# A change to a kernel

A Trainium2 kernel in raw Bass. Each change is traced through the code before it is run; then its result is given, and at the end why.

## The inputs

The reference program's inputs, by name, type and shape:

~~~text
L0_attn_x: float32 [16, 256, 128]
L0_attn_W_qkv: float32 [3072, 128]
L0_attn_b_qkv: float32 [3072]
L0_attn_W_o: float32 [128, 1024]
L0_attn_b_o: float32 [128]
L0_ffn_w_gate: int32 [384, 128]
L0_ffn_w_up: int32 [384, 128]
L0_ffn_w_down: int32 [128, 384]
L1_attn_W_qkv: float32 [128, 384]
L1_attn_b_qkv: float32 [384]
L1_attn_W_out: float32 [128, 128]
L1_attn_b_out: float32 [128]
L1_ffn_w_gate: int32 [384, 128]
L1_ffn_w_up: int32 [384, 128]
L1_ffn_w_down: int32 [128, 384]
L2_attn_Wq: float32 [128, 128]
L2_attn_Wk: float32 [128, 128]
L2_attn_Wv: float32 [128, 128]
L2_ffn_router_w: float32 [128, 4]
L2_ffn_router_b: float32 [4]
L2_ffn_wq: float32 [4, 128, 128]
L2_ffn_bq: float32 [4, 128]
L2_ffn_wk: float32 [4, 128, 128]
L2_ffn_bk: float32 [4, 128]
L2_ffn_wv: float32 [4, 128, 128]
L2_ffn_bv: float32 [4, 128]
L2_ffn_wo: float32 [4, 128, 128]
L2_ffn_bo: float32 [4, 128]
L3_attn_qkv_w: float32 [128, 384]
L3_attn_qkv_b: float32 [384]
L3_attn_out_w: float32 [128, 128]
L3_attn_out_b: float32 [128]
L3_ffn_k0: bool [256, 512]
L3_ffn_k1: bool [512, 512]
L3_ffn_k2: bool [512, 128]
L3_ffn_s0: float32 []
L3_ffn_s1: float32 []
L3_ffn_s2: float32 []
~~~

## The kernel

This version passes the check below. Parts that the changes do not touch are left out, as marked.

~~~python
from contextlib import ExitStack
import numpy as np
import concourse.bass as bass
from concourse import mybir
F32 = mybir.dt.float32
BF16 = mybir.dt.bfloat16
I32 = mybir.dt.int32
U8 = mybir.dt.uint8
ALU = mybir.AluOpType
ACT = mybir.ActivationFunctionType
AX_X = mybir.AxisListType.X
P = 128
D = 128
BATCHES = 16
SEQ = 256
# ... lines 16 to 18 left out
HEADS = 16
HD = 8
SLOT = 32
PAIRS = HEADS // 2
GROUP_ROWS = 64
MASK_ROW = 48
MAX_ROW = 49
ZERO_ROW = 51
LEAD = 4
EXPERTS = 4
# ... lines 29 to 32 left out
FREQS = D // 2 + 1
# ... lines 34 to 37 left out
class Plan:
    def __init__(self, jobs, weights, unroll, first, rounds, drain, misc_uses=()):
        self.jobs, self.weights, self.unroll, self.first = jobs, weights, unroll, first
        self.rounds, self.drain, self.misc_uses = rounds, drain, misc_uses
# ... lines 42 to 45 left out
        self.wq, self.wk, self.wv, self.wo, self.bq, self.bk, self.bqk, self.bv, self.bo = wq, wk, wv, wo, bq, bk, bqk, bv, bo
        self.bo_parts, self.wq2, self.wk2, self.rot_bias, self.tables = bo_parts, wq2, wk2, rot_bias, tables
        self.router, self.router_b, self.exp_scale, self.ones_value = router, router_b, exp_scale, ones_value
# ... lines 49 to 53 left out
def stage(nc, ctx, name):
    held = []
    def sem(n):
        held.append(ctx.enter_context(nc.semaphore(f"{name}_{n}")))
        return held[-1]
    def sb(n, shape, dt=F32):
        return ctx.enter_context(nc.sbuf_tensor(f"{name}_{n}", shape, dt))
# ... lines 61 to 76 left out
def batch_stats(dve, m, b):
    for t in range(2):
        last = dve.bn_stats(m.stats2[:, b, t, :], m.x32[:, b, t, :])
    return last
def group_stats(dve, m, g):
    for k in range(4):
        last = dve.bn_stats(m.stats4[:, g, k, :], m.x4[:, g, k, :])
# ... lines 84 to 86 left out
        sem, sb, begin = stage(nc, ctx, name)
# ... lines 88 to 92 left out
        mean, dif, var, root, rstd, tmp, guarded, shift = (small[:, k, :] for k in range(8))
        stats_done, dve_step, guarded_ready, root_ready = sem("stats_done"), sem("dve_step"), sem("guarded_ready"), sem("root_ready")
# ... lines 95 to 167 left out
        self.plan, self.at = plan, at
        self.turns = turns
        self.past = turns * plan.unroll if turns is not None else 0
    def has(self, off):
        return 0 <= self.at + off < self.plan.jobs
    def known(self, off, least=0):
        return self.at + off >= least
    def n(self, off, per=1, plus=0):
        return self.past * per + ((self.at + off) * per + plus)
    def parity(self, off):
        return (self.at + off) % 2
    def quarter(self, off):
        return (self.at + off) % 4
    def expert(self, off):
        return (self.at + off) % self.plan.weights
    def batch(self, off):
        b = (self.at + off) // self.plan.weights
        return b if self.turns is None else self.turns * (self.plan.unroll // self.plan.weights) + b
# ... lines 186 to 189 left out
        step = self.at + off - uses[mine][1]
# ... lines 191 to 194 left out
def wait_alone(engine, sem, value, passed):
    engine.wait_ge(sem, value)
    engine.sem_inc(passed, 1)
def pipeline(engine, plan, step):
    for at in range(-LEAD, plan.first):
        step(Step(plan, at, None))
    with engine.Fori(0, plan.rounds) as turns:
        for u in range(plan.unroll):
            step(Step(plan, plan.first + u, turns))
    for at in range(plan.first + plan.rounds * plan.unroll, plan.jobs + plan.drain):
# ... lines 205 to 212 stand in the diff
        projections = 2 if rotary else 1
        raw = sb("raw", [P, projections, 2, SEQ])
        turned = sb("turned", [P, 2, SEQ]) if rotary else None
        rest = sb("rest", [P, 2, SEQ])
        parts = sb("parts", [P, 2, 3, SEQ], BF16)
# ... lines 218 to 226 stand in the diff
        yT = sb("yT", [P, SEQ])
        psS = [ctx.enter_context(nc.psum_tensor(f"{name}_psS{k}", [P, 512], F32)) for k in range(2)]
        psT = [ctx.enter_context(nc.psum_tensor(f"{name}_psT{k}", [P, 512], F32)) for k in range(2)]
        psO = [ctx.enter_context(nc.psum_tensor(f"{name}_psO{k}", [P, 512], F32)) for k in range(2)]
        shared = [ctx.enter_context(nc.psum_tensor(f"{name}_shared{k}", [P, 512], F32)) for k in range(2)]
        scratch = nc.dram_tensor(f"{name}_scratch", (2, 2, 3, P, SEQ), BF16, kind="Internal").ap()
        stats_done = sem("stats_done")
        ones_set, mask_cleared, tokens_ready = sem("ones_set"), sem("mask_cleared"), sem("tokens_ready")
        sp_passed, pool_passed = sem("sp_passed"), sem("pool_passed")
        misc_full = [sem("misc_full0"), sem("misc_full1")]
        misc_taken = [sem("misc_taken0"), sem("misc_taken1")]
        turned_ready, raw_ready, high_ready = sem("turned_ready"), sem("raw_ready"), sem("high_ready")
        rest_ready, middle_ready = sem("rest_ready"), sem("middle_ready")
# ... lines 240 to 251 stand in the diff
        def wait_taken_alone(engine, s, kind, off, passed):
            bank, count = s.use(kind, off)
            wait_alone(engine, misc_taken[bank], count, passed)
        def wait_full(engine, s, kind, off):
            bank, count = s.use(kind, off)
            engine.wait_ge(misc_full[bank], count)
            return shared[bank], misc_taken[bank]
        block = begin()
        @block.sync
        def _(sp):
# ... lines 262 to 304 stand in the diff
            pe.wait_ge(ones_set, 1)
            if clear_mask:
                pe.wait_ge(mask_cleared, 32)
            def fill(s, kind, off):
                bank, count = s.use(kind, off)
                if s.turns is not None or count > 1:
                    pe.wait_ge(misc_taken[bank], count - 1)
                return shared[bank], misc_full[bank]
            def project_qk(s, kind, wq, wk):
                pe.wait_ge(tokens_ready, s.n(3, 1, 1))
                ps, full = fill(s, kind, 3)
                xc = xcur[:, s.quarter(3), :]
# ... lines 317 to 395 stand in the diff
                    mm = pe.matmul(ps[:, t * D:(t + 1) * D], yT[:, t * P:(t + 1) * P], w.wo[:, e, :], start=False, stop=True)
                mm.then_inc(full, 1)
# ... lines 398 to 423 stand in the diff
            def copy_qk(s, kind, which):
                ps, taken = wait_full(act, s, kind, 3)
                if which == 0 and s.known(3, 1):
                    if rotary:
# ... lines 428 to 430 left out
                e = s.expert(3)
                for k in range(2):
                    bias = w.rot_bias[:, 2 * which + k:2 * which + k + 1] if rotary else (w.bq, w.bk)[k][:, e:e + 1]
# ... lines 434 to 476 stand in the diff
            for i in range(2):
                last = dve.memset(values[:, :, :, 8 * i:8 * i + 8, 9 * i + HD:9 * i + HD + 1], w.ones_value)
# ... lines 479 to 518 stand in the diff
                                                     scalar=m.gate[:, b, t, e:e + 1], in1=m.x32[:, b, t, :],
                                                     op0=ALU.mult, op1=ALU.add)
                else:
# ... lines 522 to 541 stand in the diff
            def tokens(s):
                if s.known(4, 4):
                    wait_taken_alone(pool, s, "v", 0, pool_passed)
                pool.tensor_copy(xcur[:, s.quarter(4), :], m.xT16[:, s.batch(4), :]).then_inc(tokens_ready, 1)
# ... lines 546 to 554 left out
            def split(s):
# ... lines 556 to 561 left out
                if s.known(3, 1):
                    wait_alone(pool, parts_saved, s.n(3, 16), pool_passed)
                pool.tensor_copy(parts[:, :, 0, :], whole).then_inc(high_ready, 1)
                wait_alone(pool, high_ready, s.n(3, 1, 1), pool_passed)
                pool.tensor_tensor(rest[:, :, :], whole, parts[:, :, 0, :], ALU.subtract).then_inc(rest_ready, 1)
                wait_alone(pool, rest_ready, s.n(3, 1, 1), pool_passed)
# ... lines 568 to 593 stand in the diff
    plan = Plan(jobs=jobs, weights=L0_PAIRS, unroll=L0_PAIRS, first=L0_PAIRS + 2,
                           rounds=BATCHES - 2, drain=2)
    with ExitStack() as ctx:
# ... lines 597 to 603 stand in the diff
        negmax = sb("negmax", [P, 2, 4])
        sums = sb("sums", [P, 2, 4])
        rsum = sb("rsum", [P, 2, 4])
        zT = sb("zT", [P, 2, SEQ])
# ... lines 608 to 614 stand in the diff
        pv_ready, zT_ready, out_done, x_updated = sem("pv_ready"), sem("zT_ready"), sem("out_done"), sem("x_updated")
        out_step, pool_passed, stats_done = sem("out_step"), sem("pool_passed"), sem("stats_done")
        block = begin()
        @block.sync
        def _(sp):
            for dst, src in m.later_loads:
# ... lines 621 to 627 stand in the diff
                        wait_alone(pool, v_projected, s.n(2), pool_passed)
                    pool.tensor_copy(xcur[:, :], m.xT16[:, s.batch(2), :]).then_inc(tokens_ready, 1)
                if s.has(-1):
                    wait_alone(pool, rsum_ready, s.n(-1, 1, 1), pool_passed)
                    if s.known(-1, 2):
                        wait_alone(pool, pv_ready, s.n(-1, 1, -1), pool_passed)
                    pool.tensor_tensor(vr[:, s.parity(-1), :, :], v[:, s.parity(-1), :, :],
                                       rsum[:, s.parity(-1), :].unsqueeze(2).to_broadcast([P, 4, L0_HD]), ALU.mult).then_inc(vr_ready, 1)
# ... lines 636 to 655 stand in the diff
                    pe.wait_ge(tokens_ready, s.batch(1) + 1)
                if s.known(1, 1):
                    pe.wait_ge(q_ready, s.n(1))
                    pe.wait_ge(k_ready, s.n(1))
                pe.matmul(psQ[:, 0:SEQ], w.wq[:, p * P:(p + 1) * P], xcur[:, :], start=True, stop=True)
                pe.matmul(psQ[:, SEQ:512], w.wk[:, p * P:(p + 1) * P], xcur[:, :], start=True, stop=True).then_inc(qk_projected, 1)
                if s.known(1, 1):
                    pe.wait_ge(v_ready, s.n(1))
                for t in range(2):
                    mm = pe.matmul(psV[:, t * P:(t + 1) * P], xcur[:, t * P:(t + 1) * P], w.wv[:, p * P:(p + 1) * P], start=True, stop=True)
                mm.then_inc(v_projected, 1)
            def prob_values(s):
                b = s.parity(-1)
                pe.wait_ge(vr_ready, s.n(-1, 1, 1))
                if s.known(-1, 1):
                    pe.wait_ge(zT_ready, s.n(-1))
                for h in range(2):
                    pe.matmul(psZ[64 * h:64 * h + 64, P:SEQ], vr[:, b, 2 * h + 1, :], probs[:, b, h, SEQ:384], start=True, stop=False,
                              tile_position=(0, 64 * h), skip_group_check=True)
                for h in range(2):
                    mm = pe.matmul(psZ[64 * h:64 * h + 64, 0:SEQ], vr[:, b, 2 * h, :], probs[:, b, h, 0:SEQ], start=False, stop=True,
                                   tile_position=(0, 64 * h), skip_group_check=True)
                mm.then_inc(pv_ready, 1)
            def project_out(s):
# ... lines 680 to 683 left out
                for t in range(2):
                    mm = pe.matmul(psX[:, t * D:(t + 1) * D], zT[:, b, t * P:(t + 1) * P], w.wo[:, p, :],
                                   start=(p == 0 and t == 0), stop=False, skip_group_check=True)
                mm.then_inc(out_step, 1)
                if p == L0_PAIRS - 1:
                    for t in range(2):
                        mm = pe.matmul(psX[:, t * D:(t + 1) * D], m.ones[:, :], w.bo[:, :], start=False, stop=True, skip_group_check=True)
# ... lines 691 to 701 stand in the diff
                    prob_values(s)
# ... lines 703 to 716 stand in the diff
                        act.wait_ge(negmax_ready, s.n(0, 2, h + 1))
                        if h == 0 and s.known(0, 2):
                            act.wait_ge(pv_ready, s.n(0, 1, -1))
                        act.activation(probs[:, a, h, 0:SEQ], psS[a][h][:, 0:SEQ], ACT.Exp, bias=negmax[:, a, 2 * h:2 * h + 1],
# ... lines 721 to 723 left out
                if s.has(-1):
                    act.wait_ge(pv_ready, s.n(-1, 1, 1))
                    if s.known(-1, 2):
                        act.wait_ge(out_step, s.n(-1, 1, -1))
                    act.activation(zT[:, s.parity(-1), :], psZ[:, 0:SEQ], ACT.Copy).then_inc(zT_ready, 1)
# ... lines 729 to 735 stand in the diff
                    a = s.parity(0)
                    for h in range(2):
                        dve.wait_ge(scores_ready, s.n(0, 2, h + 1))
                        if s.known(0, 2):
                            dve.wait_ge(exp_done, s.n(0, 2, h - 3))
# ... lines 741 to 752 left out
                if s.has(-2) and s.expert(-2) == L0_PAIRS - 1:
                    b = s.batch(-2)
                    dve.wait_ge(out_done, b + 1)
                    dve.tensor_tensor(m.x16[:, b, :], psX[:, 0:SEQ], m.x16[:, b, :], ALU.add).then_inc(x_updated, 1)
                    dve.wait_ge(x_updated, b + 1)
# ... lines 758 to 768 stand in the diff
                dve.tensor_tensor(v[:, c, :, :].rearrange("p (h t) d -> p t h d", h=2),
                                  psV[:, 0:SEQ].rearrange("p (t h d) -> p t h d", t=2, h=2),
                                  w.bv[:, p * P:(p + 1) * P].rearrange("p (h d) -> p h d", h=2).unsqueeze(1).to_broadcast([P, 2, 2, L0_HD]),
                                  ALU.add).then_inc(v_ready, 1)
            pipeline(dve, plan, step)
def swiglu(nc, m, name, w):
    with ExitStack() as ctx:
        sem, sb, begin = stage(nc, ctx, name)
        silu = sb("silu", [P, 2, 512])
        hidden = sb("hidden", [P, 2, HCH, 512])
        pb = lambda n: ctx.enter_context(nc.psum_tensor(f"{name}_{n}", [P, 512], F32))
# ... lines 780 to 782 left out
        stats_done = sem("stats_done")
        block = begin()
        plan = Plan(jobs=GROUPS, weights=1, unroll=2, first=2, rounds=(GROUPS - 3) // 2, drain=1)
# ... lines 786 to 810 left out
            def step(s):
                if s.has(0):
                    for c in range(HCH):
                        act.wait_ge(projected, s.n(0, HCH, c + 1))
                        if s.known(0, 1) or c >= 2:
                            act.wait_ge(hidden_ready, s.n(0, HCH, c - 1))
                        b = bank(s, c)
                        act.activation(silu[:, b, :], gate[b][:, :], ACT.Silu).then_inc(silu_ready, 1)
# ... lines 819 to 837 left out
def sign_mlp(nc, m, w):
    CH = FF3 // P
    with ExitStack() as ctx:
        sem, sb, begin = stage(nc, ctx, "mlp")
        h0 = sb("h0", [P, 2, CH, 512])
        h1 = sb("h1", [P, CH, 512])
        pb = lambda n: ctx.enter_context(nc.psum_tensor(f"mlp_{n}", [P, 512], F32))
# ... lines 845 to 847 left out
        plan = Plan(jobs=GROUPS, weights=1, unroll=2, first=2, rounds=(GROUPS - 4) // 2, drain=1)
# ... lines 849 to 877 left out
            def step(s):
                for c in range(CH):
                    if s.has(1):
                        act.wait_ge(p0, s.n(1, CH, c + 1))
                        if c == 0 and s.known(1, 2):
                            act.wait_ge(p1, s.n(1, CH, -CH))
                        act.activation(h0[:, s.parity(1), c, :], banks0[c % 2][:, :], ACT.Relu, scale=w.s[:, 0:1]).then_inc(h0_ready, 1)
# ... lines 885 to 887 left out
            def step(s):
                for c in range(CH):
                    if c == 2 and s.has(-1):
                        g = s.batch(-1)
                        dve.wait_ge(out_ready, s.n(-1, 1, 1))
                        dve.scalar_tensor_tensor(out=m.xg[:, g, :], in0=out[s.parity(-1)][:, :], scalar=w.s[:, 2:3], in1=m.xg[:, g, :],
                                                 op0=ALU.mult, op1=ALU.add).then_inc(x_updated, 1)
                    if s.has(0):
                        dve.wait_ge(p1, s.n(0, CH, c + 1))
                        if c == 0 and s.known(0, 1):
                            dve.wait_ge(out_ready, s.n(0))
                        dve.tensor_scalar(h1[:, c, :], banks1[c % 2][:, :], w.s[:, 1:2], 0.0, ALU.mult, ALU.max).then_inc(h1_ready, 1)
            pipeline(dve, plan, step)
def fourier_attention(nc, m, w):
    F2 = 2 * FREQS
    with ExitStack() as ctx:
        sem, sb, begin = stage(nc, ctx, "fft")
        xcur = sb("xcur", [P, 2, SEQ])
# ... lines 906 to 913 left out
        qT = sb("qT", [FREQS, 2, SEQ])
# ... lines 915 to 918 left out
        pb = lambda n: ctx.enter_context(nc.psum_tensor(f"fft_{n}", [P, 512], F32))
        psP, psQ, psC, psX = [pb("psP0"), pb("psP1")], pb("psQ"), pb("psC"), pb("psX")
        tokens_ready, projected, kqv_ready, dve_step, power_ready, size_ready = (
            sem("tokens_ready"), sem("projected"), sem("kqv_ready"), sem("dve_step"), sem("power_ready"), sem("size_ready"))
# ... lines 923 to 925 left out
        pool_passed, across_ready, stats_done = sem("pool_passed"), sem("across_ready"), sem("stats_done")
        block = begin()
        plan = Plan(jobs=BATCHES, weights=1, unroll=2, first=3, rounds=(BATCHES - 6) // 2, drain=0)
# ... lines 929 to 933 left out
            def step(s):
                if s.has(3):
                    if s.known(3, 2):
                        wait_alone(pool, projected, s.n(1, 1, 1), pool_passed)
                    pool.tensor_copy(xcur[:, s.parity(3), :], m.xT16[:, s.batch(3), :]).then_inc(tokens_ready, 1)
# ... lines 939 to 1059 left out
        sem, sb, begin = stage(nc, ctx, "router")
# ... lines 1061 to 1072 left out
        psT = ctx.enter_context(nc.psum_tensor("router_psT", [P, 512], F32))
# ... lines 1074 to 1159 left out
        rows = []
# ... lines 1161 to 1163 left out
        for row in rows:
            sp.dma_start(row, m.ones_bf[:, 0:4 * PAIRS * SEQ // P]).then_inc(rows_set, 16)
        sp.wait_ge(rows_set, 16 * len(rows))
def load(nc, m, a):
    W = Weights
    ctx = m.ctx
    sb = lambda n, s, dt=F32: ctx.enter_context(nc.sbuf_tensor(n, s, dt))
# ... lines 1171 to 1178 left out
    m.identity, m.identity_bf, m.ones = sb("identity", [P, P]), sb("identity_bf", [P, P], BF16), sb("ones", [P, P])
    m.causal, m.upto = sb("causal", [P, P], BF16), sb("upto", [P, SEQ])
# ... lines 1181 to 1184 left out
    m.mask_dram = nc.dram_tensor("mask_dram", (BATCHES, EXPERTS, SEQ), BF16, kind="Internal").ap()
    m.stackq, m.stackk = sb("stackq", [P, 4, PAIRS, SEQ], BF16), sb("stackk", [P, 4, PAIRS, SEQ], BF16)
    m.ones_bf = sb("ones_bf", [P, P], BF16)
    m.values = sb("values", [P, 2, 2, HEADS, SLOT])
    loads = []
    def held(name, shape, src, dt=F32):
        t = sb(name, shape, dt)
        full = t[tuple(slice(None) for _ in shape)]
# ... lines 1193 to 1199 left out
    rows, row_loads = [], []
# ... lines 1201 to 1204 left out
    l0_loads = len(loads)
# ... lines 1206 to 1230 left out
    m.l0_loaded, m.rest_loaded = ctx.enter_context(nc.semaphore("l0_loaded")), ctx.enter_context(nc.semaphore("rest_loaded"))
    m.l0_loads = 16 * (l0_loads + 1)
# ... lines 1233 to 1235 left out
        sem, _, begin = stage(nc, inner, "load")
# ... lines 1237 to 1267 left out
    def prepare():
        with ExitStack() as inner:
            sem, _, begin = stage(nc, inner, "prepare")
            made, folded, split_step = sem("made"), sem("folded"), sem("split_step")
            psF = inner.enter_context(nc.psum_tensor("prepare_psF", [P, 512], F32))
# ... lines 1273 to 1346 left out
    scale = np.array([np.float32(HD ** -0.5), 1.0])
# ... lines 1348 to 1403 left out
~~~

## The check

Each version is built for the chip and then run in the instruction-level simulator with its race detector on. The run must end, and the outputs must be finite and agree with the reference within bounds. A version can fail by a data race, a semaphore race, a deadlock, NaN or inf, wrong values, a read of memory that it has not written, or a refusal by the build. The simulator fills memory that was never written with NaN and refuses most reads of bytes that still belong to an earlier tile.

## Change 1, to the kernel above

~~~diff
--- before.py
+++ after.py
@@ -205,8 +205,8 @@
         step(Step(plan, at, None))
 def attention8(nc, m, name, w, weights=1, rotary=False, masked=False, clear_mask=False):
     jobs, unroll, first = BATCHES * weights, 4, 4
-    plan = Plan(jobs, weights, unroll, first, rounds=(jobs - LEAD - first) // unroll, drain=1)
-    plan.misc_uses = [("m1", 0), ("o", -1), ("v", 1), ("y", -1), ("qk", 3)] + ([("qk2", 3)] if rotary else []) + [("m0", 1), ("out", -1)]
+    plan = Plan(jobs, weights, unroll, first, rounds=(jobs - LEAD - first) // unroll, drain=2)
+    plan.misc_uses = [("qk", 3)] + ([("qk2", 3)] if rotary else []) + [("o", -2), ("m", 0), ("y", -2), ("out", -2), ("v", 0)]
     with ExitStack() as ctx:
         sem, sb, begin = stage(nc, ctx, name)
         xcur = sb("xcur", [P, 4, SEQ])
@@ -218,9 +218,9 @@
         stackq, stackk, values = m.stackq, m.stackk, m.values
         probs = sb("probs", [P, HEADS, 2 * SEQ])
         rowmax = sb("rowmax", [P, 2, HEADS, 2])
-        maxdif = sb("maxdif", [P, 2, 2, 8])
-        negmax = sb("negmax", [P, 2, 2, 2, 2, 4], BF16)
-        negmaxT = sb("negmaxT", [16, 2, SEQ], BF16)
+        maxdif = sb("maxdif", [P, 2, HEADS])
+        negmax = sb("negmax", [P, 2, 2, 2, PAIRS], BF16)
+        negmaxT = sb("negmaxT", [2 * HEADS, SEQ], BF16)
         oT = sb("oT", [P, 2, SEQ])
         rden = sb("rden", [P, 2, 2, 8])
         y = sb("y", [P, 2, D])
@@ -240,12 +240,14 @@
         parts_ready, parts_saved, stack_ready = sem("parts_ready"), sem("parts_saved"), sem("stack_ready")
         scores_ready, max_done = sem("scores_ready"), sem("max_done")
         negmax_step, negmax_ready = sem("negmax_step"), sem("negmax_ready")
-        maxrow_ready = [sem("maxrow_ready0"), sem("maxrow_ready1")]
+        maxrow_ready = sem("maxrow_ready")
         shifted_ready, exp_done = sem("shifted_ready"), sem("exp_done")
         pv_ready, oT_ready, rden_ready = sem("pv_ready"), sem("oT_ready"), sem("rden_ready")
-        stack_inc = 16 * (12 + (2 if masked else 0))
-        def group_of(u):
-            return u // 8, u // 4 % 2, u % 4
+        stack_inc = 16 * (12 + (1 if masked else 0))
+        def place(h):
+            return h // 4 % 2, 4 * (h // 8) + h % 4
+        def shifted_head(u):
+            return (-1, u + 4) if u < 12 else (0, u - 12)
         def wait_taken(engine, s, kind, off):
             bank, count = s.use(kind, off)
             engine.wait_ge(misc_taken[bank], count)
@@ -262,43 +264,46 @@
             if clear_mask:
                 for r in (0, GROUP_ROWS):
                     sp.dma_start(stackk[r + MASK_ROW:r + MASK_ROW + 1, :, :, :], stackk[r + ZERO_ROW:r + ZERO_ROW + 1, :, :, :]).then_inc(mask_cleared, 16)
-            def max_rows(s, off, half):
-                wait_taken_alone(sp, s, f"m{half}", off, sp_passed)
+            def max_rows(s):
+                wait_taken_alone(sp, s, "m", 0, sp_passed)
+                if s.known(0, 1):
+                    wait_alone(sp, shifted_ready, s.n(0, HEADS), sp_passed)
                 for g in range(2):
                     r = GROUP_ROWS * g + MAX_ROW
-                    sp.dma_start(stackq[r:r + 2, s.quarter(off), 4 * half:4 * half + 4, :],
-                                 negmaxT[8 * g:8 * g + 8, half, :]).then_inc(maxrow_ready[half], 16)
+                    sp.dma_start(stackq[r:r + 2, s.quarter(0), :, :], negmaxT[HEADS * g:HEADS * (g + 1), :]).then_inc(maxrow_ready, 16)
             def save(s):
-                wait_alone(sp, parts_ready, s.n(2, 1, 1), sp_passed)
-                if s.known(2, 1):
+                wait_alone(sp, parts_ready, s.n(3, 1, 1), sp_passed)
+                if s.known(3, 2):
                     wait_alone(sp, stack_ready, s.n(2, stack_inc), sp_passed)
-                sp.dma_start(scratch[s.parity(2)].rearrange("qk part p t -> p qk part t"),
+                sp.dma_start(scratch[s.parity(3)].rearrange("qk part p t -> p qk part t"),
                              parts[:, :, :, :]).then_inc(parts_saved, 16)
-            def stack(s):
+            def stacks(s, qk):
                 b = s.quarter(2)
-                wait_alone(sp, parts_saved, s.n(2, 16, 16), sp_passed)
-                if s.known(2, 4):
-                    wait_alone(sp, shifted_ready, s.n(-2, HEADS, HEADS), sp_passed)
+                if qk == 0:
+                    wait_alone(sp, parts_saved, s.n(2, 16, 16), sp_passed)
+                    if s.known(2, 4):
+                        wait_alone(sp, shifted_ready, s.n(-2, HEADS, HEADS), sp_passed)
                 src = scratch[s.parity(2)].rearrange("qk part (g d h) t -> qk part g d h t", g=2, h=PAIRS)
                 for g in range(2):
                     for repeats, part, row in ((3, 0, 0), (2, 1, 24), (1, 2, 40)):
                         rows = slice(GROUP_ROWS * g + row, GROUP_ROWS * g + row + 8 * repeats)
-                        sp.dma_start(stackq[rows, b, :, :], src[0, part, g, :, :, :].unsqueeze(0).to_broadcast([repeats, HD, PAIRS, SEQ])).then_inc(stack_ready, 16)
-                        sp.dma_start(stackk[rows, b, :, :], src[1, 0:repeats, g, :, :, :]).then_inc(stack_ready, 16)
-                    if masked:
-                        row = m.mask_dram[s.batch(2), s.expert(2)]
-                        r = GROUP_ROWS * g + MASK_ROW
-                        sp.dma_start(stackk[r:r + 1, b, :, :],
-                                     row.unsqueeze(0).unsqueeze(0).to_broadcast([1, PAIRS, SEQ])).then_inc(stack_ready, 16)
+                        if qk == 0:
+                            sp.dma_start(stackq[rows, b, :, :], src[0, part, g, :, :, :].unsqueeze(0).to_broadcast([repeats, HD, PAIRS, SEQ])).then_inc(stack_ready, 16)
+                        else:
+                            sp.dma_start(stackk[rows, b, :, :], src[1, 0:repeats, g, :, :, :]).then_inc(stack_ready, 16)
+                if masked and qk == 1:
+                    row = m.mask_dram[s.batch(2), s.expert(2)]
+                    sp.dma_start(stackk[MASK_ROW:P:GROUP_ROWS, b, :, :],
+                                 row.unsqueeze(0).unsqueeze(0).to_broadcast([2, PAIRS, SEQ])).then_inc(stack_ready, 16)
             def step(s):
                 if s.has(2):
+                    stacks(s, 0)
+                if s.has(0):
+                    max_rows(s)
+                if s.has(2):
+                    stacks(s, 1)
+                if s.has(3):
                     save(s)
-                if s.has(0):
-                    max_rows(s, 0, 1)
-                if s.has(2):
-                    stack(s)
-                if s.has(1):
-                    max_rows(s, 1, 0)
             pipeline(sp, plan, step)
         @block.tensor
         def _(pe):
@@ -317,79 +322,81 @@
                 pe.matmul(ps[:, 0:SEQ], wq[:, s.expert(3), :], xc, start=True, stop=True)
                 pe.matmul(ps[:, SEQ:2 * SEQ], wk[:, s.expert(3), :], xc, start=True, stop=True).then_inc(full, 1)
             def project_v(s):
-                ps, full = fill(s, "v", 1)
+                ps, full = fill(s, "v", 0)
                 for t in range(2):
-                    mm = pe.matmul(ps[:, t * D:(t + 1) * D], xcur[:, s.quarter(1), t * P:(t + 1) * P],
-                                   w.wv[:, s.expert(1), :], start=True, stop=True)
+                    mm = pe.matmul(ps[:, t * D:(t + 1) * D], xcur[:, s.quarter(0), t * P:(t + 1) * P],
+                                   w.wv[:, s.expert(0), :], start=True, stop=True)
                 mm.then_inc(full, 1)
             def scores_part(s, u, t):
-                half, i, j = group_of(u)
-                r, pr, b = GROUP_ROWS * i, 4 * half + j, s.quarter(1)
+                i, pr = place(u)
+                r, b = GROUP_ROWS * i, s.quarter(1)
                 return pe.matmul(psS[u % 2][:, t * SEQ:(t + 1) * SEQ], stackq[r:r + MAX_ROW, b, pr, t * P:(t + 1) * P],
                                  stackk[r:r + MAX_ROW, b, pr, :], start=True, stop=True, tile_position=(r, 0))
             def shifted_part(s, u, t):
-                half, i, j = group_of(u)
-                r, pr, b = GROUP_ROWS * (1 - i), 4 * half + j, s.quarter(0)
+                off, h = shifted_head(u)
+                i, pr = place(h)
+                r, b = GROUP_ROWS * i, s.quarter(off)
                 return pe.matmul(psT[u % 2][:, t * SEQ:(t + 1) * SEQ], stackk[r:r + ZERO_ROW, b, pr, t * P:(t + 1) * P],
                                  stackq[r:r + ZERO_ROW, b, pr, :], start=True, stop=True, tile_position=(r, 0))
             def score_pair(s, u):
+                off, h = shifted_head(u)
                 if s.has(1):
                     if u == 0:
                         pe.wait_ge(stack_ready, s.n(1, stack_inc, stack_inc))
                     if s.known(1, 1) or u >= 2:
                         pe.wait_ge(max_done, s.n(1, HEADS, u - 1))
-                if s.has(0):
-                    if u % 8 == 0:
-                        pe.wait_ge(maxrow_ready[u // 8], s.n(0, 32, 32))
-                    if s.known(0, 1) or u >= 2:
-                        pe.wait_ge(exp_done, s.n(0, HEADS, u - 1))
+                if s.has(off):
+                    if h == 0:
+                        pe.wait_ge(maxrow_ready, s.n(0, 32, 32))
+                    if s.known(off, 1) or h >= 2:
+                        pe.wait_ge(exp_done, s.n(off, HEADS, h - 1))
                 for t in range(2):
                     if s.has(1):
                         a = scores_part(s, u, t)
                         if t == 1:
                             a.then_inc(scores_ready, 1)
-                    if s.has(0):
+                    if s.has(off):
                         b = shifted_part(s, u, t)
                         if t == 1:
                             b.then_inc(shifted_ready, 1)
-            def prob_values(s, off, k):
+            def prob_values(s, k):
                 half, i = k // 2, k % 2
                 if k == 0:
-                    wait_taken(pe, s, "v", off)
-                pe.wait_ge(exp_done, s.n(off, HEADS, 4 * k + 4))
-                if i == 0 and s.known(off, 1):
-                    pe.wait_ge(oT_ready, s.n(off, 2, half - 1))
+                    wait_taken(pe, s, "v", -1)
+                pe.wait_ge(exp_done, s.n(-1, HEADS, 4 * k + 4))
+                if i == 0 and s.known(-1, 1):
+                    pe.wait_ge(oT_ready, s.n(-1, 2, half - 1))
                 for t in range(2):
                     for j in range(4):
-                        mm = pe.matmul(psO[half][SLOT * j:SLOT * (j + 1), 0:SEQ], values[:, s.parity(off), t, 8 * i + 4 * half + j, :],
+                        mm = pe.matmul(psO[half][SLOT * j:SLOT * (j + 1), 0:SEQ], values[:, s.parity(-1), t, 8 * i + 4 * half + j, :],
                                        probs[:, 4 * k + j, t * SEQ:(t + 1) * SEQ], start=(t == 0 and i == 0), stop=(t == 1 and i == 1),
                                        tile_position=(0, SLOT * j), skip_group_check=True)
                 mm.then_inc(pv_ready, 1)
             def turn_output(s):
-                pe.wait_ge(oT_ready, s.n(-1, 2, 2))
-                ps, full = fill(s, "o", -1)
+                pe.wait_ge(oT_ready, s.n(-2, 2, 2))
+                ps, full = fill(s, "o", -2)
                 for t in range(2):
                     for half in range(2):
                         c = (2 * t + half) * P
                         mm = pe.transpose(ps[:, c:c + P], oT[:, half, t * P:(t + 1) * P], m.identity[:, :])
                 mm.then_inc(full, 1)
-            def turn_max(s, off, half):
-                pe.wait_ge(negmax_ready, s.n(off, 2, half + 1))
-                ps, full = fill(s, f"m{half}", off)
+            def turn_max(s):
+                pe.wait_ge(negmax_ready, s.n(0, 1, 1))
+                ps, full = fill(s, "m", 0)
                 for t in range(2):
-                    mm = pe.transpose(ps[0:16, 0:P].bitcast(BF16)[:, t * P:(t + 1) * P],
-                                      negmax[:, half, t, :, :, :].rearrange("p g a h -> p (g a h)"), m.identity_bf[:, :])
+                    mm = pe.transpose(ps[0:2 * HEADS, 0:P].bitcast(BF16)[:, t * P:(t + 1) * P],
+                                      negmax[:, t, :, :, :].rearrange("p g a h -> p (g a h)"), m.identity_bf[:, :])
                 mm.then_inc(full, 1)
             def turn_y(s):
-                wait_taken(pe, s, "o", -1)
-                ps, full = fill(s, "y", -1)
+                wait_taken(pe, s, "o", -2)
+                ps, full = fill(s, "y", -2)
                 for t in range(2):
                     mm = pe.transpose(ps[:, t * P:(t + 1) * P], y[:, t, :], m.identity[:, :])
                 mm.then_inc(full, 1)
             def project_out(s):
-                wait_taken(pe, s, "y", -1)
-                ps, full = fill(s, "out", -1)
-                e = s.expert(-1)
+                wait_taken(pe, s, "y", -2)
+                ps, full = fill(s, "out", -2)
+                e = s.expert(-2)
                 for t in range(2):
                     for k in range(3):
                         pe.matmul(ps[:, t * D:(t + 1) * D], m.ones_bf[:, 0:P], w.bo_parts[:, k, e, :], start=(k == 0), stop=False)
@@ -398,26 +405,22 @@
             def step(s):
                 for u in range(HEADS):
                     score_pair(s, u)
-                    if u == 2 and s.has(-1):
-                        prob_values(s, -1, 3)
-                    if u == 4 and s.has(0):
-                        turn_max(s, 0, 1)
-                    if u == 5 and s.has(-1):
-                        turn_output(s)
-                    if u in (6, 10, 14) and s.has(0):
-                        prob_values(s, 0, (u - 6) // 4)
-                    if u == 7 and s.has(1):
-                        project_v(s)
-                    if u == 8 and s.has(-1):
-                        turn_y(s)
-                    if u == 9 and s.has(3):
+                    if u == 0 and s.has(3):
                         project_qk(s, "qk", w.wq, w.wk)
                         if rotary:
                             project_qk(s, "qk2", w.wq2, w.wk2)
-                    if u == 10 and s.has(1):
-                        turn_max(s, 1, 0)
-                    if u == 12 and s.has(-1):
+                    if u == 2 and s.has(-2):
+                        turn_output(s)
+                    if u % 4 == 3 and s.has(-1):
+                        prob_values(s, u // 4)
+                    if u == 4 and s.has(0):
+                        turn_max(s)
+                    if u == 6 and s.has(-2):
+                        turn_y(s)
+                    if u == 9 and s.has(-2):
                         project_out(s)
+                    if u == 12 and s.has(0):
+                        project_v(s)
             pipeline(pe, plan, step)
         @block.scalar
         def _(act):
@@ -434,43 +437,43 @@
                     c = act.activation(raw[:, which, k, :], ps[:, k * SEQ:(k + 1) * SEQ], ACT.Identity, bias=bias)
                 c.then_inc(taken, 1)
             def exponential(s, u):
-                act.wait_ge(shifted_ready, s.n(0, HEADS, u + 1))
-                if u % 4 == 0 and s.known(0, 1):
-                    act.wait_ge(pv_ready, s.n(0, 4, u // 4 - 3))
-                act.activation(probs[:, u, :], psT[u % 2][:, :], ACT.Exp, scale=w.exp_scale).then_inc(exp_done, 1)
+                off, h = shifted_head(u)
+                if not s.has(off):
+                    return
+                act.wait_ge(shifted_ready, s.n(off, HEADS, h + 1))
+                if h % 4 == 0 and s.known(off, 1):
+                    act.wait_ge(pv_ready, s.n(off, 4, h // 4 - 3))
+                act.activation(probs[:, h, :], psT[u % 2][:, :], ACT.Exp, scale=w.exp_scale).then_inc(exp_done, 1)
             def copy_oT(s, off, half):
                 act.wait_ge(pv_ready, s.n(off, 4, 2 * half + 2))
                 if s.known(off, 1):
                     wait_taken(act, s, "o", off - 1)
                 act.activation(oT[:, half, :], psO[half][:, 0:SEQ], ACT.Copy).then_inc(oT_ready, 1)
-            def copy_max(s, off, half):
-                ps, taken = wait_full(act, s, f"m{half}", off)
-                if s.known(off, 1):
-                    act.wait_ge(maxrow_ready[half], s.n(off, 32))
-                act.activation(negmaxT[:, half, :], ps[0:16, 0:P].bitcast(BF16), ACT.Copy).then_inc(taken, 1)
+            def copy_max(s):
+                ps, taken = wait_full(act, s, "m", 0)
+                if s.known(0, 1):
+                    act.wait_ge(maxrow_ready, s.n(0, 32))
+                act.activation(negmaxT[:, :], ps[0:2 * HEADS, 0:P].bitcast(BF16), ACT.Copy).then_inc(taken, 1)
             def copy_yT(s):
-                ps, taken = wait_full(act, s, "y", -1)
-                if s.known(-1, 1):
-                    wait_taken(act, s, "out", -2)
+                ps, taken = wait_full(act, s, "y", -2)
+                if s.known(-2, 1):
+                    wait_taken(act, s, "out", -3)
                 act.activation(yT[:, :], ps[:, 0:SEQ], ACT.Copy).then_inc(taken, 1)
             def step(s):
                 for u in range(HEADS):
-                    if u == 4 and s.has(0):
-                        copy_max(s, 0, 1)
-                    if u == 8 and s.has(-1):
+                    if u == 0 and s.has(-2):
+                        copy_oT(s, -2, 1)
+                    if u == 5 and s.has(0):
+                        copy_max(s)
+                    if u == 7 and s.has(-2):
                         copy_yT(s)
-                    if u == 11 and s.has(1):
-                        copy_max(s, 1, 0)
-                    if s.has(0):
-                        exponential(s, u)
-                    if u == 2 and s.has(-1):
-                        copy_oT(s, -1, 1)
-                    if u == 9 and s.has(3):
+                    exponential(s, u)
+                    if u == 1 and s.has(3):
                         copy_qk(s, "qk", 0)
                         if rotary:
                             copy_qk(s, "qk2", 1)
-                    if u == 11 and s.has(0):
-                        copy_oT(s, 0, 0)
+                    if u == 8 and s.has(-1):
+                        copy_oT(s, -1, 0)
             pipeline(act, plan, step)
         @block.vector
         def _(dve):
@@ -479,40 +482,40 @@
             last.then_inc(ones_set, 1)
             def maxima(s, u):
                 dve.wait_ge(scores_ready, s.n(1, HEADS, u + 1))
-                if u % 8 == 0 and s.known(1, 2):
-                    dve.wait_ge(negmax_ready, s.n(1, 2, u // 8 - 3))
+                if u == 0 and s.known(1, 2):
+                    dve.wait_ge(negmax_ready, s.n(1, 1, -1))
                 dve.tensor_reduce(rowmax[:, s.parity(1), u, :], psS[u % 2][:, :].rearrange("p (t k) -> p t k", t=2),
                                   AX_X, ALU.max).then_inc(max_done, 1)
             def write_values(s):
-                ps, taken = wait_full(dve, s, "v", 1)
-                if s.known(1, 2):
-                    dve.wait_ge(pv_ready, s.n(1, 4, -4))
-                e = s.expert(1)
+                ps, taken = wait_full(dve, s, "v", 0)
+                if s.known(0, 2):
+                    dve.wait_ge(pv_ready, s.n(0, 4, -4))
+                e = s.expert(0)
                 for i in range(2):
                     of = slice(D // 2 * (1 - i), D // 2 * (2 - i))
-                    put = dve.tensor_tensor(values[:, s.parity(1), :, 8 * i:8 * i + 8, 9 * i:9 * i + HD],
+                    put = dve.tensor_tensor(values[:, s.parity(0), :, 8 * i:8 * i + 8, 9 * i:9 * i + HD],
                                             ps[:, 0:2 * D].rearrange("p (t c) -> p t c", t=2)[:, :, of].rearrange("p t (h d) -> p t h d", d=HD),
                                             w.bv[:, e, of].rearrange("p (h d) -> p h d", d=HD).unsqueeze(1).to_broadcast([P, 2, 8, HD]), ALU.add)
                 put.then_inc(taken, 1)
             def normalise(s):
-                ps, taken = wait_full(dve, s, "o", -1)
-                if s.known(-1, 1):
-                    wait_taken(dve, s, "y", -2)
+                ps, taken = wait_full(dve, s, "o", -2)
+                if s.known(-2, 1):
+                    wait_taken(dve, s, "y", -3)
                 o = ps[:, :].rearrange("p (t h c) -> p t h c", t=2, c=SLOT)
                 for i in range(2):
                     r = dve.reciprocal(rden[:, i, :, :], o[:, :, :, 9 * i + HD])
                 r.then_inc(rden_ready, 1)
-                dve.wait_ge(rden_ready, s.n(-1, 1, 1))
+                dve.wait_ge(rden_ready, s.n(-2, 1, 1))
                 for i in range(2):
                     of = slice(D // 2 * (1 - i), D // 2 * (2 - i))
                     u = dve.tensor_tensor(y[:, :, of].rearrange("p t (h d) -> p t h d", d=HD), o[:, :, :, 9 * i:9 * i + HD],
                                           rden[:, i, :, :].unsqueeze(3).to_broadcast([P, 2, 8, HD]), ALU.mult)
                 u.then_inc(taken, 1)
             def add_output(s):
-                ps, taken = wait_full(dve, s, "out", -1)
-                if s.known(-1, 1):
-                    wait_taken(dve, s, "out", -2)
-                b, e = s.batch(-1), s.expert(-1)
+                ps, taken = wait_full(dve, s, "out", -2)
+                if s.known(-2, 1):
+                    wait_taken(dve, s, "out", -3)
+                b, e = s.batch(-2), s.expert(-2)
                 if masked:
                     for t in range(2):
                         u = dve.scalar_tensor_tensor(out=m.x32[:, b, t, :], in0=ps[:, t * D:(t + 1) * D],
@@ -522,20 +525,20 @@
                     u = dve.tensor_tensor(m.x16[:, b, :], ps[:, 0:SEQ], m.x16[:, b, :], ALU.add)
                 u.then_inc(taken, 1)
             def output_stats(s):
-                wait_taken(dve, s, "out", -1)
-                batch_stats(dve, m, s.batch(-1)).then_inc(stats_done, 1)
+                wait_taken(dve, s, "out", -2)
+                batch_stats(dve, m, s.batch(-2)).then_inc(stats_done, 1)
             def step(s):
                 for u in range(HEADS):
                     if s.has(1):
                         maxima(s, u)
-                    if u == 6 and s.has(-1):
+                    if u == 3 and s.has(-2):
                         normalise(s)
-                    if u == 8 and s.has(1):
+                    if u == 10 and s.has(-2):
+                        add_output(s)
+                    if u == 11 and s.has(-2) and s.expert(-2) == weights - 1:
+                        output_stats(s)
+                    if u == 13 and s.has(0):
                         write_values(s)
-                    if u == 13 and s.has(-1):
-                        add_output(s)
-                    if u == 14 and s.has(-1) and s.expert(-1) == weights - 1:
-                        output_stats(s)
             pipeline(dve, plan, step)
         @block.gpsimd
         def _(pool):
@@ -568,26 +571,31 @@
                 pool.tensor_copy(parts[:, :, 1, :], rest[:, :, :]).then_inc(middle_ready, 1)
                 wait_alone(pool, middle_ready, s.n(3, 1, 1), pool_passed)
                 pool.tensor_tensor(parts[:, :, 2, :], rest[:, :, :], parts[:, :, 1, :], ALU.subtract).then_inc(parts_ready, 1)
-            def split_max(s, off, half):
-                wait_alone(pool, max_done, s.n(off, HEADS, 8 * half + 8), pool_passed)
-                if s.known(off, 1):
-                    wait_taken_alone(pool, s, f"m{half}", off - 1, pool_passed)
-                mx = rowmax[:, s.parity(off), 8 * half:8 * half + 8, :].rearrange("p (g h) t -> p t g h", g=2)
-                dif = maxdif[:, half, :, :].rearrange("p t (g h) -> p t g h", g=2)
-                pool.tensor_scalar(negmax[:, half, :, :, 0, :], mx, -1.0, None, ALU.mult).then_inc(negmax_step, 1)
-                wait_alone(pool, negmax_step, s.n(off, 4, 2 * half + 1), pool_passed)
-                pool.tensor_tensor(dif, mx, negmax[:, half, :, :, 0, :], ALU.add).then_inc(negmax_step, 1)
-                wait_alone(pool, negmax_step, s.n(off, 4, 2 * half + 2), pool_passed)
-                pool.tensor_scalar(negmax[:, half, :, :, 1, :], dif, -1.0, None, ALU.mult).then_inc(negmax_ready, 1)
+            def split_max(s):
+                wait_alone(pool, max_done, s.n(0, HEADS, HEADS), pool_passed)
+                if s.known(0, 1):
+                    wait_taken_alone(pool, s, "m", -1, pool_passed)
+                for i in range(2):
+                    mx = rowmax[:, s.parity(0), :, :].rearrange("p (c g j) t -> p g t c j", c=2, g=2)[:, i, :, :, :]
+                    high = negmax[:, :, i, 0, :].rearrange("p t (c j) -> p t c j", c=2)
+                    last = pool.tensor_scalar(high, mx, -1.0, None, ALU.mult)
+                last.then_inc(negmax_step, 1)
+                wait_alone(pool, negmax_step, s.n(0, 2, 1), pool_passed)
+                for i in range(2):
+                    mx = rowmax[:, s.parity(0), :, :].rearrange("p (c g j) t -> p g t c j", c=2, g=2)[:, i, :, :, :]
+                    high = negmax[:, :, i, 0, :].rearrange("p t (c j) -> p t c j", c=2)
+                    dif = maxdif[:, :, 8 * i:8 * i + 8].rearrange("p t (c j) -> p t c j", c=2)
+                    last = pool.tensor_tensor(dif, mx, high, ALU.add)
+                last.then_inc(negmax_step, 1)
+                wait_alone(pool, negmax_step, s.n(0, 2, 2), pool_passed)
+                pool.tensor_scalar(negmax[:, :, :, 1, :], maxdif[:, :, :].rearrange("p t (g h) -> p t g h", g=2), -1.0, None, ALU.mult).then_inc(negmax_ready, 1)
             def step(s):
                 if s.has(0):
-                    split_max(s, 0, 1)
+                    split_max(s)
+                if s.has(3):
+                    split(s)
                 if s.has(4):
                     tokens(s)
-                if s.has(1):
-                    split_max(s, 1, 0)
-                if s.has(3):
-                    split(s)
             pipeline(pool, plan, step)
 def attention64(nc, m, w):
     jobs = BATCHES * L0_PAIRS
@@ -597,7 +605,7 @@
         sem, sb, begin = stage(nc, ctx, "a64")
         xcur = sb("xcur", [P, SEQ])
         qT = sb("qT", [P, 2, SEQ])
-        kT = sb("kT", [P, 2, 2, SEQ])
+        kT = sb("kT", [P, 2, SEQ])
         v = sb("v", [P, 2, 4, L0_HD])
         vr = sb("vr", [P, 2, 4, L0_HD])
         probs = sb("probs", [P, 2, 2, 384])
@@ -608,7 +616,7 @@
         pb = lambda n: ctx.enter_context(nc.psum_tensor(f"a64_{n}", [P, 512], F32))
         psQ, psV, psZ, psX = pb("psQ"), pb("psV"), pb("psZ"), pb("psX")
         psS = [[pb(f"psS{a}{h}") for h in range(2)] for a in range(2)]
-        preset, tokens_ready = sem("preset"), sem("tokens_ready")
+        tokens_ready = sem("tokens_ready")
         qk_projected, q_ready, k_ready = sem("qk_projected"), sem("q_ready"), sem("k_ready")
         v_projected, v_ready, scores_ready, negmax_ready = sem("v_projected"), sem("v_ready"), sem("scores_ready"), sem("negmax_ready")
         exp_done, rsum_ready, vr_ready = sem("exp_done"), sem("rsum_ready"), sem("vr_ready")
@@ -621,7 +629,6 @@
                 sp.dma_start(dst, src).then_inc(m.rest_loaded, 16)
         @block.gpsimd
         def _(pool):
-            pool.memset(kT[:, :, :, :], 0.0).then_inc(preset, 1)
             def step(s):
                 if s.has(2) and (s.at + 2) % L0_PAIRS == 0:
                     if s.known(2, 1):
@@ -636,20 +643,25 @@
             pipeline(pool, plan, step)
         @block.tensor
         def _(pe):
-            pe.wait_ge(preset, 1)
             pe.wait_ge(m.l0_loaded, m.l0_loads)
-            def scores(s, h):
+            def scores(s):
                 a = s.parity(0)
-                if h == 0:
-                    pe.wait_ge(q_ready, s.n(0, 1, 1))
-                    pe.wait_ge(k_ready, s.n(0, 1, 1))
+                pe.wait_ge(q_ready, s.n(0, 1, 1))
+                pe.wait_ge(k_ready, s.n(0, 1, 1))
                 if s.known(0, 2):
-                    pe.wait_ge(exp_done, s.n(0, 2, h - 3))
-                ps = psS[a][h]
-                pe.matmul(ps[:, 0:P], m.identity_bf[:, :], m.causal[:, :], start=True, stop=False, skip_group_check=True)
-                pe.matmul(ps[:, 0:SEQ], kT[:, a, h, 0:P], qT[:, a, :], start=False, stop=True, skip_group_check=True)
-                pe.matmul(ps[:, SEQ:384], kT[:, a, h, P:SEQ], qT[:, a, P:SEQ], start=True, stop=False, skip_group_check=True)
-                pe.matmul(ps[:, SEQ:384], m.identity_bf[:, :], m.causal[:, :], start=False, stop=True, skip_group_check=True).then_inc(scores_ready, 1)
+                    pe.wait_ge(exp_done, s.n(0, 2, -2))
+                for h in range(2):
+                    diagonal = psS[a][h][:, :].rearrange("p (t c) -> p t c", t=2)[:, :, 0:P]
+                    pe.matmul(diagonal, m.identity_bf[:, :], m.causal[:, :].unsqueeze(1).to_broadcast([P, 2, P]),
+                              start=True, stop=False, skip_group_check=True)
+                for h in range(2):
+                    r = slice(64 * h, 64 * h + 64)
+                    pe.matmul(psS[a][h][:, 0:SEQ], kT[r, a, 0:P], qT[r, a, :], start=False, stop=False,
+                              tile_position=(64 * h, 0), skip_group_check=True)
+                for h in range(2):
+                    r = slice(64 * h, 64 * h + 64)
+                    pe.matmul(psS[a][h][:, SEQ:384], kT[r, a, P:SEQ], qT[r, a, P:SEQ], start=False, stop=True,
+                              tile_position=(64 * h, 0), skip_group_check=True).then_inc(scores_ready, 1)
             def project(s):
                 p = s.expert(1)
                 if p == 0:
@@ -691,11 +703,9 @@
                     mm.then_inc(out_done, 1)
             def step(s):
                 if s.has(0):
-                    scores(s, 0)
+                    scores(s)
                 if s.has(1):
                     project(s)
-                if s.has(0):
-                    scores(s, 1)
                 if s.has(-2):
                     project_out(s)
                 if s.has(-1):
@@ -703,14 +713,7 @@
             pipeline(pe, plan, step)
         @block.scalar
         def _(act):
-            act.wait_ge(m.l0_loaded, m.l0_loads)
-            def step(s):
-                if s.has(1):
-                    act.wait_ge(qk_projected, s.n(1, 1, 1))
-                    if s.known(1, 2):
-                        act.wait_ge(scores_ready, s.n(1, 2, -2))
-                    p = s.expert(1)
-                    act.activation(qT[:, s.parity(1), :], psQ[:, 0:SEQ], ACT.Identity, bias=w.bqk[:, p, 0:1]).then_inc(q_ready, 1)
+            def step(s):
                 if s.has(0):
                     a = s.parity(0)
                     for h in range(2):
@@ -729,7 +732,6 @@
             pipeline(act, plan, step)
         @block.vector
         def _(dve):
-            dve.wait_ge(preset, 1)
             dve.wait_ge(m.l0_loaded, m.l0_loads)
             def step(s):
                 if s.has(0):
@@ -758,11 +760,11 @@
                     batch_stats(dve, m, b).then_inc(stats_done, 1)
             def take_kv(s):
                 c, p = s.parity(1), s.expert(1)
-                dve.wait_ge(q_ready, s.n(1, 1, 1))
-                for h in range(2):
-                    r = slice(64 * h, 64 * h + 64)
-                    k = dve.tensor_scalar(kT[r, c, h, :], psQ[r, SEQ:512], w.bqk[r, p, 1:2], None, ALU.add)
-                k.then_inc(k_ready, 1)
+                dve.wait_ge(qk_projected, s.n(1, 1, 1))
+                if s.known(1, 2):
+                    dve.wait_ge(scores_ready, s.n(1, 2, -2))
+                dve.tensor_scalar(qT[:, c, :], psQ[:, 0:SEQ], w.bqk[:, p, 0:1], None, ALU.add).then_inc(q_ready, 1)
+                dve.tensor_scalar(kT[:, c, :], psQ[:, SEQ:512], w.bqk[:, p, 1:2], None, ALU.add).then_inc(k_ready, 1)
                 dve.wait_ge(v_projected, s.n(1, 1, 1))
                 if s.known(1, 2):
                     dve.wait_ge(vr_ready, s.n(1, 1, -1))
~~~

### Trace

1. Hunks in order.
- Plan: `drain=2`; `misc_uses` reordered with one `m`; `maxdif`, `negmax`, `negmaxT` reshaped.
- Semaphores: one `maxrow_ready`; `stack_inc` 16*(12+1) if masked; `group_of` replaced by `place` and `shifted_head`.
- SP: one `max_rows`; `stack` split into `stacks(s, 0)` and `stacks(s, 1)`; `save` moved to offset 3 and to the end of the step; both mask rows in one DMA.
- PE: new `scores_part`, `shifted_part`, `score_pair`; output offsets -2; `project_v` at offset 0.
- ACT, DVE, Pool: the same offsets, and `split_max` over all 16 heads.
- a64: `kT` loses its padded axis, `preset` goes, scores use row tiles, and q moves from ACT to DVE.

2. Do the shared-bank fills follow the list? PE order is qk (u=0), qk2, o (u=2), m (4), y (6), out (9), v (12), which is the order of `misc_uses`. ACT takes qk at 1, m at 5, y at 7; DVE takes o at 3, out at 10, v at 13. The body of `use` is left out. The printed orders agree, and each fill waits for `count - 1`.

3. Does the delayed exponential chain deadlock? In step 5, u=0..11 shifts job 4 heads 4..15, and u=12..15 shifts job 5 heads 0..3. At u=12 PE waits `maxrow_ready` >= 5*32+32 = 192. SP needs `shifted_ready` >= 80, which is heads through 15 of job 4, issued at u=11. Pool needs `max_done` >= 96, finished in step 4. The m transpose stands at u=4. No cycle. `prob_values` k=0..3 at u=3, 7, 11, 15 needs job 4 heads through 3, 7, 11, 15, each produced at least four units earlier. In the last steps, at=17 serves off -2 as job 15, so drain 2 covers it.

4. Buffer reuse. `probs` h=0 of job 5 waits `pv_ready` >= 17, which is k=0 of job 4, at u=3. `values` for job 5 waits `pv_ready` >= 16, so job 3 is complete. `oT` half 0 of job 4 (ACT u=8) waits for o of job 3, filled at u=2. PE at k=2 of job 4 waits `oT_ready` >= 8, and half 1 of job 3 is copied at u=0. All are held by waits.

5. Max rows. `negmax[:, t, g, a, h]` flattens to 32 rows; group g owns rows 16g..16g+15 as (a, h), and the destination is 2 x 8 x 256. Both sides hold 4096 elements. `rowmax` split as (c g j) gives head 8c+4g+j, hence row group g and pair 4c+j, the same as `place`. The free sizes of `mx`, `high` and `dif` are all 2x2x4.

6. Stack DMAs. Step 5 issues job 7 into slot 3, after `shifted_ready` of job 3. Per job there are 12 increments, plus one when masked. `save` of job 8 waits for `7*stack_inc`. Can other increments meet that? Job 7's DMAs are already issued, and job 6's completion was not awaited before they were: `save` of job 7 in step 4 waited only `6*stack_inc`. In the old order `save(2)` waited for job 6's stacks before job 7's were issued. Between the two stands only `parts_saved` of job 7, a DMA issued on the same queue after job 6's stacks. The DMA page of the Trainium skill says completion is not FIFO per issuing engine, so PE's wait for `7*stack_inc` could be met by a mixture. This is a possible semaphore race, depending on whether same-queue completion counts as ordering.

7. Which heads does each `probs` slot hold now? Removed: `r, pr, b = GROUP_ROWS * (1 - i), ...` in `shifted_part`. Added: `i, pr = place(h)` and `r, b = GROUP_ROWS * i`. Take h=0: i=0, pr=0, r=0. The stacks put `(g d h)` group g at rows 64g, so `probs[:, 0, :]` now holds channel group 0, pair 0. Before, u=0 read r=64, which is group 1.

8. Which values meet it? `prob_values` with k=0, j=0 has half=0, i=0 and reads `values[:, ..., 8*0 + 0 + 0, :]` against `probs[:, 0, ...]`. `write_values` keeps `of = slice(D // 2 * (1 - i), D // 2 * (2 - i))`; for i=0 that is columns 64..127, group 1. `normalise` keeps the same `of`, so the result goes to y columns 64..127. Old pairing: q/k group 1 with v group 1. New pairing: q/k group 0 with v group 1.

9. Does h=4 undo it? i=1, r=64, so group 1; k=1 reads values slots 8.., with `of` = 0..63, group 0. Crossed again, and h=8..15 likewise with pairs 4..7. Could `shifted_head` compensate? Its h is used for `probs` and for `place` alike, so the shift by 4 changes timing only. No weight-preparation line is in the diff, so `wq`, `wk`, `wv` keep the layout of the passing code. The denominators come from the same probs and stay nonzero, so the result is finite but wrong.

10. a64 scores. The diagonal matmul with `start=True` clears the bank and writes columns 0..127 and 256..383. The next, `start=False`, adds on 0..127 and overwrites 128..255; the last adds on 256..383. Row tile 0 writes `psS[a][0]` and tile 64 writes `psS[a][1]`, different banks. `exp_done` >= 2*at-2 frees the slot. The moving operand is [P,2,128] with step 0, read only, 256 columns.

11. a64 q on DVE. `take_kv` waits `qk_projected` and `scores_ready` >= 2*at, so job at-1 has read the same parity. PE waits both `q_ready` and `k_ready`. `preset` is gone with all its waits. ACT's printed operands use no loaded constant. DVE still waits `l0_loaded`.

12. Weighing. The crossed head groups are certain on every schedule and give finite wrong attention outputs. The `stack_ready` mixture of step 6 would be met earlier if the detector treats same-queue DMAs as unordered, but `parts_saved` of a later DMA on that queue may satisfy it. The forecast is a finished run whose outputs disagree with the reference, with a semaphore race as second candidate.

Verdict before the run: it gives wrong values (chance of passing: 8 in 100).

### Result

The version failed with a semaphore race.

~~~text
SemaphoreRace: SP (I-3555) increments semaphore 176:a1_stack_ready from 192 to 208 and is not ordered after PE (I-3908)'s wait for it >= 192, which can be met by SP (I-3538) (incremented it to 16), SP (I-3539) (incremented it to 32), SP (I-3540) (incremented it to 48), SP (I-3541) (incremented it to 64), SP (I-3542) (incremented it to 80), SP (I-3543) (incremented it to 96), SP (I-3544) (incremented it to 112), SP (I-3545) (incremented it to 128), SP (I-3546) (incremented it to 144), SP (I-3547) (incremented it to 160), SP (I-3548) (incremented it to 176), SP (I-3549) (incremented it to 192) and also by SP (I-3539) (incremented it to 32), SP (I-3540) (incremented it to 48), SP (I-3541) (incremented it to 64), SP (I-3542) (incremented it to 80), SP (I-3543) (incremented it to 96), SP (I-3544) (incremented it to 112), SP (I-3545) (incremented it to 128), SP (I-3546) (incremented it to 144)
~~~

## Trying a fix

Step 6 found it: I-3555 is job 1's first stack DMA, while PE's wait for 192 counts job 0's twelve. SP must await earlier jobs' stacks before issuing more, so save's wait moves there. Steps 7 to 9 name a second fault, the crossed `of`, mended too.

~~~diff
--- before.py
+++ after.py
@@ -274,6 +274,4 @@
             def save(s):
                 wait_alone(sp, parts_ready, s.n(3, 1, 1), sp_passed)
-                if s.known(3, 2):
-                    wait_alone(sp, stack_ready, s.n(2, stack_inc), sp_passed)
                 sp.dma_start(scratch[s.parity(3)].rearrange("qk part p t -> p qk part t"),
                              parts[:, :, :, :]).then_inc(parts_saved, 16)
@@ -282,4 +280,6 @@
                 if qk == 0:
                     wait_alone(sp, parts_saved, s.n(2, 16, 16), sp_passed)
+                    if s.known(2, 1):
+                        wait_alone(sp, stack_ready, s.n(2, stack_inc), sp_passed)
                     if s.known(2, 4):
                         wait_alone(sp, shifted_ready, s.n(-2, HEADS, HEADS), sp_passed)
@@ -493,5 +493,5 @@
                 e = s.expert(0)
                 for i in range(2):
-                    of = slice(D // 2 * (1 - i), D // 2 * (2 - i))
+                    of = slice(D // 2 * i, D // 2 * (i + 1))
                     put = dve.tensor_tensor(values[:, s.parity(0), :, 8 * i:8 * i + 8, 9 * i:9 * i + HD],
                                             ps[:, 0:2 * D].rearrange("p (t c) -> p t c", t=2)[:, :, of].rearrange("p t (h d) -> p t h d", d=HD),
@@ -508,5 +508,5 @@
                 dve.wait_ge(rden_ready, s.n(-2, 1, 1))
                 for i in range(2):
-                    of = slice(D // 2 * (1 - i), D // 2 * (2 - i))
+                    of = slice(D // 2 * i, D // 2 * (i + 1))
                     u = dve.tensor_tensor(y[:, :, of].rearrange("p t (h d) -> p t h d", d=HD), o[:, :, :, 9 * i:9 * i + HD],
                                           rden[:, i, :, :].unsqueeze(3).to_broadcast([P, 2, 8, HD]), ALU.mult)
~~~

Job 1's increments now follow all twelve of job 0, and so on for each job. The wait needs only DMAs of the previous step, so it adds no cycle, and `save` still follows it, which protects the scratch. Both `of` slices now name group `i`, as `place` does, so values and `y` agree with `probs`. The remaining risk is a later fault that the race hid, in the masked or rotary stages or in left-out lines. Chance of passing: 82 in 100.

The patched version passed the check.

The run confirms that the patched version passes; it was not run on a chip. The patch cures the race: PE's wait can be met only by the finished stacks of the job it is about to read and of the jobs before it. The two `of` hunks were not run apart from the moved wait, so neither is proven alone, though steps 7 to 9 give their arithmetic.

## Why change 1 failed

The rule is in the message and on the DMA page of the Trainium skill: DMAs in flight on one semaphore can fill each other's count. In the passing kernel, `save` at offset 2 waited `s.n(2, stack_inc)` under `s.known(2, 1)`, ahead of `stack` in the same step.

For the second fault: the `of` slice that fills a `values` slot and the one that empties it must name the channel group whose probabilities that slot meets.

Whether a chip would be harmed is not shown by the run.

The trace in hindsight. Step 6 reached the right place and the right mixture, then weakened it: "depending on whether same-queue completion counts as ordering". Step 12 went further: "`parts_saved` of a later DMA on that queue may satisfy it". The page that step 6 itself cites names the completion semaphore as the ordering an author has and says that the same queue is no substitute. Tracing job 1 instead of job 7 would have shown it plainly: its save has no `stack_ready` wait, and PE's wait for 192 is open to job 1's increments. The ranking in step 12 then put wrong values first, although the race is met earlier, at the first scores.

Steps 7 to 9 hold on the printed lines. No run showed the wrong values by themselves: the race was reported first, and the patched version changes both `of` slices together with the wait.

To carry over. When a change moves a wait between rounds of DMAs that share a semaphore, check for the first two jobs whether every increment of one job is awaited before the next job's DMAs are issued, or else whether those DMAs are ordered after the wait that counts the first job's increments. Either order is enough; here neither held. Here the completion of a later DMA from the same engine, `parts_saved`, did not stand in for that wait.
